# A change to a kernel

A Trainium2 kernel in raw Bass. Each change is traced through the code before it is run; then its result is given, and at the end why.

## The inputs

From the reference program:

~~~python
kernel_name = 'mk_flamingo_gated_d2_seqx_r4_841d1a'
~~~

The reference program's inputs, by name, type and shape:

~~~text
x: float32 [16, 256, 256]
ctx_1024: float32 [16, 77, 256]
g_xattn: float32 [2]
g_ffn: float32 [2]
L0_xattn_Wq: float32 [256, 256]
L0_xattn_bq: float32 [256]
L0_xattn_Wk: float32 [256, 16]
L0_xattn_bk: float32 [16]
L0_xattn_Wv: float32 [256, 16]
L0_xattn_bv: float32 [16]
L0_ffn_ln_gamma: float32 [256]
L0_ffn_ln_beta: float32 [256]
L0_ffn_mu: float32 [256, 16, 16]
L0_ffn_scale: float32 [1]
L0_ffn_w1: float32 [16, 256, 64]
L0_ffn_b1: float32 [16, 64]
L0_ffn_w2: float32 [16, 64, 256]
L0_ffn_b2: float32 [16, 256]
L1_xattn_w1: float32 [256, 1024]
L1_xattn_b1: float32 [1024]
L1_xattn_w2: float32 [1024, 256]
L1_xattn_b2: float32 [256]
L1_xattn_g1: float32 [256]
L1_xattn_beta1: float32 [256]
L1_xattn_g2: float32 [256]
L1_xattn_beta2: float32 [256]
L1_xattn_g3: float32 [256]
L1_xattn_beta3: float32 [256]
L1_ffn_gate_w: float32 [8, 256]
L1_ffn_W1: float32 [8, 384, 256]
L1_ffn_W2: float32 [8, 256, 192]
L1_ffn_Ws1: float32 [768, 256]
L1_ffn_Ws2: float32 [256, 384]
~~~

## The kernel

This version passes the check below. Parts that the changes do not touch are left out, as marked.

~~~python
from contextlib import ExitStack
import concourse.bass as bass
from concourse import mybir
F32 = mybir.dt.float32
F32R = mybir.dt.float32r
F16 = mybir.dt.float16
BF16 = mybir.dt.bfloat16
U32 = mybir.dt.uint32
ALU = mybir.AluOpType
ACT = mybir.ActivationFunctionType
AX = mybir.AxisListType
P = 128
NB, S, D = 16, 256, 256
TT = S // P
KD = D // P
# ... lines 16 to 19 left out
SLOTS = NE0 * NS0
# ... lines 21 to 31 left out
NBLK = NB * S // TB
BT = TB // P
# ... lines 34 to 36 left out
    def __init__(self, sem, per=1, step=1):
        self.sem, self.per, self.step = sem, per, step
def need(eng, sig, b, count=None):
    count = sig.per if count is None else count
    eng.wait_ge(sig.sem, (b * sig.per + count) * sig.step)
def alone(eng):
    eng.nop(nofuse=True)
def reuse(eng, sig, b, count=None):
    if isinstance(b, int) and b == 0:
        return
    count = sig.per if count is None else count
    eng.wait_ge(sig.sem, (b * sig.per + (count - sig.per)) * sig.step)
# ... lines 49 to 55 left out
def reuse2(eng, sig, b, count=None):
# ... lines 57 to 79 left out
class Kernel:
# ... lines 81 to 83 left out
    def sb(self, ctx, name, shape, dt=F32):
        return ctx.enter_context(self.nc.sbuf_tensor(name, shape, dt))
    def ps(self, ctx, name, shape, dt=F32):
        return ctx.enter_context(self.nc.psum_tensor(name, shape, dt))
    def sig(self, ctx, name, per=1, step=1):
        sem = ctx.enter_context(self.nc.semaphore(name))
        self.used.append(sem.num)
        return Signal(sem, per, step)
# ... lines 92 to 100 left out
    def build(self):
        nc = self.nc
        self.routes = nc.dram_tensor("routes", [NE1 * BT, P], F32, kind="Internal").ap()
        with ExitStack() as whole:
            self.X = self.sb(whole, "x_all", [P, NB, TT, D])
# ... lines 106 to 109 left out
            with ExitStack() as moe:
                self.CT = self.sb(moe, "combineT_all", [P, NB, TT, S])
                self.SL = self.sb(moe, "slots_all", [P, KD, NB, SLOTS])
# ... lines 113 to 124 left out
                    self.f2h = self.sb(mlp, "f_w2_hi", [P, FC, D], F32R)
                    self.f2l = self.sb(mlp, "f_w2_lo", [P, FC, D], F32R)
                    self.fb1 = self.sb(mlp, "f_b1", [P, FC])
                    self.rows = self.sb(mlp, "f_rows", [P, 7, D])
                    with ExitStack() as c:
                        self.phase_b(c)
                    with ExitStack() as c:
                        self.phase_c(c)
            self.clear_signals()
            with ExitStack() as c:
                self.phase_d(c)
    def stage_slot(self, n):
        return self.early[:, (n % SLOT) * CW:(n % SLOT + 1) * CW]
    def phase_a(self, c):
        nc, ins = self.nc, self.ins
        X, CT, SL, ident = self.X, self.CT, self.SL, self.ident
        sb = lambda n, s, d=F32: self.sb(c, n, s, d)
        sig = lambda n, per=1, step=1: self.sig(c, n, per, step)
        wq = sb("wq", [P, KD, D])
        wk = sb("wk", [P, KD, P])
        wv = sb("wv", [P, KD, P])
        bq = sb("bq", [P, KD])
        bk = sb("bk", [P, 1])
        bvt = sb("bv_gated", [P, G, HD])
        scale0 = sb("scale0", [P, 1])
        gam0 = sb("gamma0", [P, D])
        bet0 = sb("beta0", [P, D])
        ones = sb("ones", [P, P])
        gmask = sb("group_mask", [P, UG])
        mu = sb("mu", [P, KD, SLOTS])
        mu_sq = sb("mu_sq", [P, KD, SLOTS])
        mu_ss = sb("mu_ss", [P, KD])
        mu_rn = sb("mu_rn", [P, KD])
        mu_diag = sb("mu_diag", [P, KD, P])
        mu_unit = sb("mu_unit", [P, KD, SLOTS])
        ctxT = sb("ctx_turned", [P, KD, P])
        kT = sb("kT", [P, L])
        kblock = sb("kblock", [P, UG, L])
        vpart = sb("vpart_all", [L, NB, 3, HD + 1], BF16)
        vres = sb("vres", [L, 3, HD])
        z = sb("z", [P, TT, D])
        zT = sb("zT", [P, KD, S])
        qT = sb("qT", [P, KD, S])
        mx = sb("mx", [P, UG])
        prob = sb("prob", [P, 2, UG, L])
        prob2 = sb("prob_lo_hi", [P, 2, UG, L, 2], F16)
        probT = sb("probT", [L, G, G, G])
        exp_bias = sb("exp_bias", [P, 1])
        osum = sb("osum", [P, TT, G, HD + 1])
        orec = sb("orec", [P, TT, G])
        oprod = sb("oprod", [P, TT, G, HD])
        mv1 = sb("mv1", [P, TT, 2])
        bs1 = sb("bs1", [P, TT, 6])
        rs1 = sb("rs1", [P, TT])
        bs2 = sb("bs2", [P, TT, 6])
        mv2 = sb("mv2", [P, TT, 2])
        rs2 = sb("rs2", [P, TT])
        xg = sb("xg", [P, TT, D])
        xn = sb("xn", [P, TT, D])
        sq = sb("sq", [P, TT, D])
        ss = sb("ss", [P, TT])
        ru = sb("ru", [P, TT])
        xu = sb("xu", [P, TT, D])
        xuT = sb("xuT", [P, KD, S])
        negmax = sb("negmax", [P, 2, TT])
# ... lines 190 to 195 stand in the diff
        psS = self.ps(c, "ps_scores", [P, 2, 512])
        psT = self.ps(c, "ps_probT", [P, UG, P])
        psB = psT[:, UG // 2:UG, :].rearrange("p g q -> p (g q)")
        psR = self.ps(c, "ps_turned", [P, 512])
        psL = self.ps(c, "ps_logits", [P, 2, 256])
        psM = self.ps(c, "ps_logitsT", [P, 2, 256])
        const_in, mu_in, experts_in = sig("const_in", 1, 16), sig("mu_in", 1, 16), sig("experts_in", 1, 16)
        x_in, ctx_in = sig("x_in", 1, 16), sig("ctx_in", 1, 16)
        filled, id_done, gate_done, bv_done = sig("filled"), sig("id_done"), sig("gate_done"), sig("bv_done")
        mu_sq_done, mu_ss_mm, mu_ss_ev, mu_rn_done = sig("mu_sq_done"), sig("mu_ss_mm"), sig("mu_ss_ev"), sig("mu_rn_done")
        mu_diag_done, mu_bc_mm, mu_done = sig("mu_diag_done"), sig("mu_bc_mm"), sig("mu_done")
        v_out, kv_mm, kb_done, v_step = sig("v_out"), sig("kv_mm"), sig("kb_done"), sig("v_step", 5)
        st1, mv1_done, rs1_step, z_done = sig("st1"), sig("mv1_done"), sig("rs1_step", 2), sig("z_done")
        zt_mm, zt_ev, q_mm, q_ev = sig("zt_mm"), sig("zt_ev"), sig("q_mm"), sig("q_ev")
        sc_mm, mx_done, sub_done, exp_done = sig("sc_mm", 4), sig("mx_done", 4), sig("sub_done", 4), sig("exp_done", 4)
        hi_done, lo_done, pt_mm, pt_ev = sig("hi_done", 4), sig("lo_done", 4), sig("pt_mm", 4), sig("pt_ev", 4)
        pv_mm, osum_done = sig("pv_mm", 4), sig("osum_done", 4)
# ... lines 213 to 219 stand in the diff
        row = lambda ap, n: spread(ap.rearrange("(a d) -> a d", a=1), 0, n)
        const_loads = [
            (wq[:], ins["L0_xattn_Wq"].rearrange("(k p) f -> p k f", p=P)),
            (wk[:], ins["wk8"].rearrange("(k p) f -> p k f", p=P)),
            (wv[:, :, 0:HD], ins["L0_xattn_Wv"].rearrange("(k p) f -> p k f", p=P)),
            (bq[:], ins["bq_cols"]),
            (bk[:], ins["bk8"].rearrange("(p a) -> p a", a=1)),
            (bvt[:], spread(spread(ins["L0_xattn_bv"].rearrange("(a b d) -> a b d", a=1, b=1), 0, P), 1, G)),
            (scale0[:], row(ins["L0_ffn_scale"], P)),
            (gam0[:], row(ins["L0_ffn_ln_gamma"], P)),
            (bet0[:], row(ins["L0_ffn_ln_beta"], P)),
            (self.gates[:, 0:2], row(ins["g_xattn"], P)),
            (self.gates[:, 2:4], row(ins["g_ffn"], P)),
        ]
        expert_loads = [(self.w1, ins["w1_pairs"].rearrange("(k p) (q h) -> p k q h", p=P, h=P)),
                        (self.w2, ins["L0_ffn_w2"].rearrange("(q j) h d -> (j h) q d", j=2)),
                        (self.b1[:], ins["b1_cols"]), (self.b2[:], ins["b2_cols"])]
        block = c.enter_context(nc.Block())
        PRE, MID, OUT, MIX = range(4)
        def unit_steps(u):
# ... lines 240 to 246 stand in the diff
                 (MIX, "combine"), (OUT, "out_sum", 3), (MID, "high_part", 1), (MIX, "turn_comb"), (MIX, "dispatch"),
                 (MID, "scores", 2), (OUT, "out_rec"), (MIX, "normalise"), (MIX, "combineT_out"), (PRE, "kv"),
                 (MID, "low_part", 0), (MIX, "disp_scale"), (MID, "turn_p", 0), (MID, "row_max", 2),
                 (MIX, "turn_disp"), (OUT, "out_scale"), (MID, "low_part", 1), (MID, "scores_out", 2),
                 (PRE, "kv_move"), (MID, "probT_out", 0), (PRE, "turn_z"), (MIX, "disp_out"), (MID, "exps", 2),
                 (PRE, "zT_out"), (OUT, "x1"), (MID, "scores", 3), (OUT, "ln2_stats"), (MID, "high_part", 2),
                 (MID, "low_part", 2), (MID, "turn_p", 1), (MID, "row_max", 3), (OUT, "ln2_mean"),
                 (MIX, "slot_inputs"), (PRE, "queries"), (MID, "probT_act", 1), (MID, "scores_out", 3),
                 (MID, "exps", 3), (OUT, "ln2_center"), (PRE, "kv_out"), (MID, "high_part", 3), (OUT, "rstd2"),
                 (MID, "low_part", 3), (MID, "turn_p", 2), (PRE, "q_out"), (OUT, "ln2_scale"), (MIX, "comb_scale"),
                 (OUT, "squares"), (OUT, "runit"), (PRE, "add_bv"), (MID, "probT_out", 2), (MIX, "slots_out"),
                 (OUT, "unit"), (PRE, "v_parts")]
        @block.sync
        def _(sp):
            def load_x(b):
                sp.dma_start(at(X, b), ins["x"].rearrange("b (t p) d -> p b t d", p=P)[:, b] if isinstance(b, int)
                             else at(ins["x"].rearrange("b (t p) d -> p b t d", p=P), b)).then_inc(x_in.sem, 16)
            def load_ctx(b):
                reuse(sp, kv_mm, b)
                src = ins["ctxT"].rearrange("b (k p) l -> p b k l", p=P)
                sp.dma_start(ctxT[:, :, 0:L], at(src, b)).then_inc(ctx_in.sem, 16)
            sp.dma_start(mu[:], ins["L0_ffn_mu"].rearrange("(k p) e s -> p k (e s)", p=P)).then_inc(mu_in.sem, 16)
            load_x(0)
            sp.wait_ge(filled.sem, 1)
            load_ctx(0)
            for dst, src in const_loads[:len(const_loads) // 2]:
                sp.dma_start(dst, src).then_inc(const_in.sem, 16)
            with sp.Fori(1, NB) as b:
                sp.wait_ge(x_in.sem, b * 16)
                load_x(b)
                load_ctx(b)
            for dst, src in expert_loads:
                sp.dma_start(dst, src).then_inc(experts_in.sem, 16)
            sp.wait_ge(experts_in.sem, 16 * len(expert_loads))
        all_const = 16 * len(const_loads)
        def probT_part(eng, copy, b, u):
            need(eng, pt_mm, b, u + 1)
            if u < 2:
                reuse(eng, pv_mm, b)
            tile, g0 = u // 2, (u % 2) * UG
            dst = probT[:, tile * UG:(tile + 1) * UG, :, g0:g0 + UG].rearrange("k h t g -> k (h t) g")
            copy(dst, psT[0:L].rearrange("k g q -> k q g")).then_inc(pt_ev.sem, 1)
        @block.gpsimd
        def _(pool):
            pool.memset(ident[:], 0.0)
            pool.memset(gmask[:], 1.0)
            pool.memset(ones[:], 1.0)
            pool.memset(exp_bias[:], 6.0)
            pool.memset(self.minus_half[:], -0.5)
            pool.memset(wv[:, :, HD:P], 0.0)
            pool.memset(vpart[:, :, 0, HD:HD + 1], 1.0)
            pool.memset(vpart[:, :, 1:3, HD:HD + 1], 0.0)
            pool.memset(ctxT[:], 0.0).then_inc(filled.sem, 1)
            pool.wait_ge(filled.sem, 1)
            pool.affine_select(out=ident[:], in_=ident[:], compare_op=ALU.not_equal, fill=1.0, base=0,
                               pattern=[[-1, P]], channel_multiplier=1).then_inc(id_done.sem, 1)
            pool.affine_select(out=gmask[:], in_=gmask[:], compare_op=ALU.is_ge, fill=0.0, base=0,
                               pattern=[[-HD, UG]], channel_multiplier=1).then_inc(id_done.sem, 1)
            pool.wait_ge(id_done.sem, 2)
            pool.affine_select(out=gmask[:], in_=gmask[:], compare_op=ALU.is_ge, fill=0.0, base=HD - 1,
                               pattern=[[HD, UG]], channel_multiplier=-1).then_inc(id_done.sem, 1)
            pool.wait_ge(mu_ss_ev.sem, 1)
            pool.tensor_tensor(mu_rn[:], mu_ss[:], self.minus_half[:, 0:KD], ALU.pow).then_inc(mu_rn_done.sem, 1)
            pool.wait_ge(gate_done.sem, 1)
            pool.wait_ge(const_in.sem, all_const)
# ... lines 312 to 314 left out
            def rstd1(b):
# ... lines 316 to 320 left out
            def add_bv(b):
                need(pool, z_done, b)
                alone(pool)
                pool.tensor_tensor(at(X, b), at(X, b), spread(bvt[:].rearrange("p (a g) d -> p a (g d)", a=1), 1, TT),
# ... lines 325 to 349 left out
                pool.tensor_scalar(rs2[:], mv2[:, :, 1], 1.0 + LN_EPS, LN_EPS * LN_EPS, ALU.mult, ALU.add)\
                    .then_inc(rs2_step.sem, 1)
                need(pool, rs2_step, b, 1)
                pool.tensor_tensor(rs2[:], rs2[:], self.minus_half[:, 0:TT], ALU.pow).then_inc(rs2_step.sem, 1)
            def runit(b):
                need(pool, ss_done, b)
                reuse(pool, xu_done, b)
                alone(pool)
                pool.tensor_scalar(ru[:], ss[:], L2_EPS * L2_EPS, None, ALU.max).then_inc(ru_step.sem, 1)
                need(pool, ru_step, b, 1)
                pool.tensor_tensor(ru[:], ru[:], self.minus_half[:, 0:TT], ALU.pow).then_inc(ru_step.sem, 1)
            run(pool, order, dict(rstd1=rstd1, add_bv=add_bv, low_part=low_part, v_parts=v_parts, rstd2=rstd2, runit=runit), NB)
        @block.scalar
        def _(act):
            for dst, src in const_loads[len(const_loads) // 2:]:
                nc.scalar.dma_start(dst, src).then_inc(const_in.sem, 16)
            act.wait_ge(const_in.sem, all_const)
            act.activation(self.gates[:], self.gates[:], ACT.Tanh).then_inc(gate_done.sem, 1)
            act.wait_ge(filled.sem, 1)
            def zT_out(b):
                need(act, zt_mm, b)
                reuse(act, q_mm, b)
                act.copy(zT[:].rearrange("p k s -> p (k s)"), psA[:]).then_inc(zt_ev.sem, 1)
            def q_out(b):
                need(act, q_mm, b)
                reuse(act, sc_mm, b)
                for k in range(KD):
                    ins_ = act.activation(qT[:, k, :], psA[:, k * S:(k + 1) * S], ACT.Identity, bias=bq[:, k:k + 1])
                ins_.then_inc(q_ev.sem, 1)
            def kv_move(b):
                need(act, kv_mm, b)
                reuse(act, v_step, b)
                reuse(act, kb_done, b)
                act.copy(kT[:], psA[:, 0:L])
                act.copy(vres[:, 0, :], psA[0:L, P:P + HD]).then_inc(v_out.sem, 1)
            def high_part(b, u):
                need(act, exp_done, b, u + 1)
                if u < 2:
                    reuse(act, pt_mm, b, 3 + u)
                else:
                    need(act, pt_mm, b, u - 1)
                act.copy(prob2[:, u % 2, :, :, 1], prob[:, u % 2]).then_inc(hi_done.sem, 1)
            def probT_act(b, u):
                probT_part(act, act.copy, b, u)
            def unit(b):
                need(act, ru_step, b)
                reuse(act, xut_mm, b)
                for t in range(TT):
                    ins_ = act.mul(xu[:, t, :], xn[:, t, :], ru[:, t:t + 1])
                ins_.then_inc(xu_done.sem, 1)
            def disp_scale(b):
                need(act, rec_done, b)
                need(act, de_done, b)
                for t in range(TT):
                    ins_ = act.mul(dispT[:, t, :], dispT[:, t, :], erec[:, 1, t:t + 1])
                ins_.then_inc(dn_done.sem, 1)
            def exps(b, u):
                need(act, sub_done, b, u + 1)
                act.activation(prob[:, u % 2], prob[:, u % 2], ACT.Exp, scale=float(D) ** -0.5,
                               bias=exp_bias[:, 0:1]).then_inc(exp_done.sem, 1)
            def squares(b):
                need(act, xn_done, b)
                reuse(act, ss_done, b)
                reuse(act, ru_step, b, 1)
                for t in range(TT):
                    ins_ = act.activation(sq[:, t, :], xn[:, t, :], ACT.Square, accum_out=ss[:, t:t + 1])
# ... lines 416 to 423 stand in the diff
                reuse(act, rec_done, b, 1)
                for t in range(TT):
                    ins_ = act.activation(comb[:, t, :], psL[:, t, :], ACT.Exp, bias=negmax[:, 0, t:t + 1],
                                          accum_out=esum[:, 0, t:t + 1])
                ins_.then_inc(ce_done.sem, 1)
            def dispatch(b):
                need(act, nm_done, b, 2)
                reuse(act, dt_mm, b)
                reuse(act, rec_done, b, 2)
                for t in range(TT):
                    ins_ = act.activation(dispT[:, t, :], psM[:, t, :], ACT.Exp, bias=negmax[:, 1, t:t + 1],
                                          accum_out=esum[:, 1, t:t + 1])
                ins_.then_inc(de_done.sem, 1)
            def combineT_out(b):
                need(act, ct_mm, b)
                act.copy(at(CT, b), psR[:].rearrange("p (k s) -> p k s", k=TT)).then_inc(ct_ev.sem, 1)
            def disp_out(b):
                need(act, dt_mm, b)
                reuse(act, sl_mm, b)
                act.copy(disp[:].rearrange("p k s -> p (k s)"), psR[:]).then_inc(dt_ev.sem, 1)
            def slots_out(b):
                need(act, sl_mm, b)
                for k in range(KD):
                    dst = SL[:, k, b, :] if isinstance(b, int) else SL[:, k, bass.ds(b, 1), :].rearrange("p a s -> p (a s)")
                    ins_ = act.copy(dst, psL[:, k, :])
# ... lines 449 to 455 stand in the diff
            dve.wait_ge(mu_in.sem, 16)
            dve.tensor_tensor(mu_sq[:], mu[:], mu[:], ALU.mult).then_inc(mu_sq_done.sem, 1)
            dve.wait_ge(mu_ss_mm.sem, 1)
            dve.tensor_scalar(mu_ss[:], psA[:].rearrange("p (k s) -> p k s", k=KD)[:, :, 0], L2_EPS * L2_EPS, None, ALU.max)\
               .then_inc(mu_ss_ev.sem, 1)
            dve.wait_ge(mu_rn_done.sem, 1)
            dve.wait_ge(id_done.sem, 3)
            for k in range(KD):
                last = dve.tensor_scalar(mu_diag[:, k, :], ident[:], mu_rn[:, k:k + 1], None, ALU.mult)
            last.then_inc(mu_diag_done.sem, 1)
            dve.wait_ge(mu_bc_mm.sem, 1)
            dve.wait_ge(const_in.sem, all_const)
            dve.scalar_tensor_tensor(out=mu_unit[:], in0=mu[:], scalar=scale0[:, 0:1],
                                     in1=spread(psB[:, 0:SLOTS].rearrange("p (a s) -> p a s", a=1), 1, KD), op0=ALU.mult, op1=ALU.mult)\
               .then_inc(mu_done.sem, 1)
            def kv_out(b):
                need(dve, v_out, b)
                reuse(dve, sc_mm, b)
                dve.scalar_tensor_tensor(out=kblock[:], in0=spread(kT[:].rearrange("p (a l) -> p a l", a=1), 1, UG),
                                         scalar=bk[:, 0:1], in1=spread(gmask[:].rearrange("p (g a) -> p g a", a=1), 2, L),
                                         op0=ALU.add, op1=ALU.mult).then_inc(kb_done.sem, 1)
            def stats(b, src, bs, st, readers):
                reuse(dve, readers, b)
                alone(dve)
                for t in range(TT):
                    last = dve.bn_stats(bs[:, t, :], src[:, t, :])
                last.then_inc(st.sem, 1)
            def aggregate(b, bs, mv, st, done):
                need(dve, st, b)
                alone(dve)
                for t in range(TT):
                    last = dve.bn_aggr(mv[:, t, :], bs[:, t, :])
                last.then_inc(done.sem, 1)
            def ln1_stats(b):
                need(dve, x_in, b)
                stats(b, at(X, b), bs1, st1, z_done)
            def ln1_mean(b):
                aggregate(b, bs1, mv1, st1, mv1_done)
            def ln1_apply(b):
                need(dve, rs1_step, b)
                reuse(dve, zt_mm, b)
                x = at(X, b)
                for t in range(TT):
                    last = dve.tensor_scalar(z[:, t, :], x[:, t, :], mv1[:, t, 0:1], rs1[:, t:t + 1], ALU.subtract, ALU.mult)
                last.then_inc(z_done.sem, 1)
            score_groups = psS[:, :, 0:UG // 2 * L].rearrange("p c (g l) -> p c g l", l=L)
            def row_max(b, u):
                need(dve, sc_mm, b, u + 1)
                dve.tensor_reduce(mx[:].rearrange("p (c g) -> p c g", c=2), score_groups, AX.X, ALU.max)\
                   .then_inc(mx_done.sem, 1)
            def scores_out(b, u):
                need(dve, mx_done, b, u + 1)
                if u < 2:
                    reuse(dve, lo_done, b, 3 + u)
                else:
                    need(dve, lo_done, b, u - 1)
                dve.tensor_tensor(prob[:, u % 2].rearrange("p (c g) l -> p c g l", c=2), score_groups,
                                  spread(mx[:].rearrange("p (c g a) -> p c g a", c=2, a=1), 3, L),
                                  ALU.subtract).then_inc(sub_done.sem, 1)
            def probT_out(b, u):
                probT_part(dve, dve.tensor_copy, b, u)
            def out_sum(b, w):
                need(dve, pv_mm, b, w + 1)
                bank = (psA, psB)[w % 2]
                dve.tensor_reduce(osum[:, w // 2, (w % 2) * 8:(w % 2) * 8 + 8, :],
                                  bank[:, 0:8 * 3 * (HD + 1)].rearrange("p (h c d) -> p h d c", h=8, c=3),
                                  AX.X, ALU.add).then_inc(osum_done.sem, 1)
            def out_rec(b):
                need(dve, osum_done, b)
                dve.reciprocal(orec[:], osum[:, :, :, HD]).then_inc(o_step.sem, 1)
            def out_scale(b):
                need(dve, o_step, b, 1)
                dve.scalar_tensor_tensor(out=oprod[:].rearrange("p t g d -> p (t g) d"),
                                         in0=osum[:, :, :, 0:HD].rearrange("p t g d -> p (t g) d"), scalar=self.gates[:, 0:1],
                                         in1=spread(orec[:].rearrange("p t (g a) -> p (t g) a", a=1), 2, HD),
                                         op0=ALU.mult, op1=ALU.mult).then_inc(o_step.sem, 1)
            def x1(b):
                need(dve, o_step, b, 2)
                need(dve, xb_done, b)
                dve.tensor_tensor(at(X, b), at(X, b), oprod[:].rearrange("p t g d -> p t (g d)"), ALU.add).then_inc(x1_done.sem, 1)
            def ln2_stats(b):
                need(dve, x1_done, b)
                stats(b, at(X, b), bs2, st2, xn_done)
            def ln2_mean(b):
                aggregate(b, bs2, mv2, st2, mv2_done)
            def ln2_center(b):
                x = at(X, b)
                need(dve, mv2_done, b)
                for t in range(TT):
                    last = dve.scalar_tensor_tensor(out=xg[:, t, :], in0=x[:, t, :], scalar=mv2[:, t, 0:1], in1=gam0[:],
                                                    op0=ALU.subtract, op1=ALU.mult)
                last.then_inc(xg_done.sem, 1)
            def ln2_scale(b):
                need(dve, rs2_step, b)
                need(dve, xg_done, b)
                reuse(dve, sl_mm, b)
                reuse(dve, ss_done, b)
                for t in range(TT):
                    last = dve.scalar_tensor_tensor(out=xn[:, t, :], in0=xg[:, t, :], scalar=rs2[:, t:t + 1], in1=bet0[:],
# ... lines 555 to 563 stand in the diff
                dve.tensor_reduce(negmax[:, 1, :], psM[:], AX.X, ALU.max, negate=True).then_inc(nm_done.sem, 1)
            def normalise(b):
                need(dve, ce_done, b)
                dve.reciprocal(erec[:, 0, :], esum[:, 0, :]).then_inc(rec_done.sem, 1)
                need(dve, de_done, b)
                dve.reciprocal(erec[:, 1, :], esum[:, 1, :]).then_inc(rec_done.sem, 1)
            def comb_scale(b):
                need(dve, rec_done, b)
                dve.tensor_scalar(at2(self.rcomb, b), erec[:, 0, :], self.gates[:, 2:3], None, ALU.mult)
            run(dve, order, dict(kv_out=kv_out, ln1_stats=ln1_stats, ln1_apply=ln1_apply, row_max=row_max, scores_out=scores_out,
                                 probT_out=probT_out, out_sum=out_sum, x1=x1, out_rec=out_rec, out_scale=out_scale, ln1_mean=ln1_mean, ln2_mean=ln2_mean,
                                 neg_maxT=neg_maxT, comb_scale=comb_scale, ln2_stats=ln2_stats, ln2_center=ln2_center, ln2_scale=ln2_scale,
                                 neg_max=neg_max, normalise=normalise), NB)
        @block.tensor
        def _(pe):
            def mm(out, lhsT, rhs, start=True, stop=True):
                return pe.matmul(out, lhsT, rhs, start=start, stop=stop)
            pe.wait_ge(filled.sem, 1)
            pe.wait_ge(mu_sq_done.sem, 1)
            for h in range(KD):
                for k in range(KD):
                    last = mm(psA[:, h * 256:h * 256 + P], mu_sq[:, k, h * P:(h + 1) * P], ones[:], k == 0, k == KD - 1)
            last.then_inc(mu_ss_mm.sem, 1)
            pe.wait_ge(mu_diag_done.sem, 1)
            for h in range(KD):
                last = mm(psB[:, h * P:(h + 1) * P], ones[:], mu_diag[:, h, :])
            last.then_inc(mu_bc_mm.sem, 1)
            pe.wait_ge(mu_done.sem, 1)
            pe.wait_ge(const_in.sem, all_const)
            def turn4(dst, src):
                for k in range(2):
                    for t in range(2):
                        last = pe.transpose(dst[:, k * S + t * P:k * S + (t + 1) * P], src[:, t, k * P:(k + 1) * P], ident[:])
                return last
            def kv(b):
                need(pe, ctx_in, b)
                reuse2(pe, osum_done, b)
                for k in range(KD):
                    mm(psA[:, 0:P], wk[:, k, :], ctxT[:, k, :], k == 0, k == KD - 1)
                for k in range(KD):
                    last = mm(psA[:, P:2 * P], ctxT[:, k, :], wv[:, k, :], k == 0, k == KD - 1)
                last.then_inc(kv_mm.sem, 1)
            def turn_z(b):
                need(pe, z_done, b)
                need(pe, v_out, b)
                turn4(psA, z).then_inc(zt_mm.sem, 1)
            def queries(b):
                need(pe, zt_ev, b)
                for m in range(KD):
                    for k in range(KD):
                        last = mm(psA[:, m * S:(m + 1) * S], wq[:, k, m * P:(m + 1) * P], zT[:, k, :], k == 0, k == KD - 1)
                last.then_inc(q_mm.sem, 1)
            def scores(b, u):
                tile, chunk = u // 2, u % 2
                if u == 0:
                    need(pe, q_ev, b)
                    need(pe, kb_done, b)
                    reuse(pe, sub_done, b)
                else:
                    need(pe, sub_done, b, u)
                for h in range(2):
                    last = mm(psS[:, h, 0:UG // 2 * L], qT[:, chunk, tile * P:(tile + 1) * P],
                              kblock[:, h * UG // 2:(h + 1) * UG // 2, :].rearrange("p g l -> p (g l)"))
                last.then_inc(sc_mm.sem, 1)
            def turn_p(b, u):
                need(pe, lo_done, b, u + 1)
                if u == 0:
                    reuse(pe, pt_ev, b)
                    reuse(pe, osum_done, b)
                else:
                    need(pe, pt_ev, b, u)
                pairs = prob2[:, u % 2].rearrange("p g l two -> p g (l two)").bitcast(F32)
                for g in range(UG):
                    last = pe.transpose(psT[0:L, g, :], pairs[:, g, :], ident[:])
                last.then_inc(pt_mm.sem, 1)
            def values(b, w):
                tile, half = w // 2, w % 2
                bank = (psA, psB)[half]
                if w == 0:
                    need(pe, pt_ev, b)
                    need(pe, v_step, b)
                if w >= 2:
                    need(pe, osum_done, b, w - 1)
                both = probT[:].rearrange("k h t g -> k h (t g)").bitcast(F16)\
                               .rearrange("k h (q two) -> k h q two", two=2)
                W = 3 * (HD + 1)
                rhs = at(vpart, b).rearrange("k c d -> k (c d)")
                for h in range(8):
                    for part in (1, 0):
                        last = mm(bank[:, h * W:(h + 1) * W], both[:, half * 8 + h, tile * P:(tile + 1) * P, part], rhs,
                                  part == 1, part == 0)
                last.then_inc(pv_mm.sem, 1)
            def turn_xu(b):
                need(pe, xu_done, b)
                reuse(pe, dt_ev, b)
                turn4(psR, xu).then_inc(xut_mm.sem, 1)
            def logits(b):
                need(pe, xut_ev, b)
                reuse(pe, sl_ev, b)
                for t in range(TT):
                    for k in range(KD):
# ... lines 665 to 676 stand in the diff
            def turn_disp(b):
                need(pe, dn_done, b)
                need(pe, ct_ev, b)
                turn4(psR, dispT).then_inc(dt_mm.sem, 1)
            def slot_inputs(b):
                need(pe, dt_ev, b)
                need(pe, ce_done, b)
                for k in range(KD):
                    for t in range(TT):
                        last = mm(psL[:, k, :], xn[:, t, k * P:(k + 1) * P], disp[:, t, :], t == 0, t == TT - 1)
                last.then_inc(sl_mm.sem, 1)
            run(pe, order, dict(kv=kv, turn_z=turn_z, queries=queries, scores=scores, turn_p=turn_p, values=values,
                                turn_xu=turn_xu, logits=logits, logitsT=logitsT, turn_comb=turn_comb, turn_disp=turn_disp,
                                slot_inputs=slot_inputs), NB)
    def phase_b(self, c):
        nc, ins, SL = self.nc, self.ins, self.SL
        sb = lambda n, s, d=F32: self.sb(c, n, s, d)
        sig = lambda n, per=1, step=1: self.sig(c, n, per, step)
        w1, w2, b1, b2 = self.w1, self.w2, self.b1, self.b2
        wst = sb("f_w_stage", [P, 2, FF])
        hT = [sb(f"e_hT{j}", [P, NB * NS0]) for j in range(2)]
        psH = [self.ps(c, f"ps_hidden{j}", [P, 512]) for j in range(2)]
        psO = [self.ps(c, f"ps_slot_out{j}", [P, KD, NB, NS0]) for j in range(2)]
        zero_done = sig("e_zero_done")
        wst_in, wh_done, wl_done, rows_in = sig("wst_in", 1, 16), sig("wh_done"), sig("wl_done"), sig("rows_in", 1, 16)
        h_mm, h_ev, o_mm, o_ev = sig("e_h_mm"), sig("e_h_ev"), sig("e_o_mm"), sig("e_o_ev")
        row = lambda ap: spread(ap.rearrange("(a d) -> a d", a=1), 0, P)
        names = ["L1_xattn_g1", "L1_xattn_beta1", "L1_xattn_g2", "L1_xattn_beta2", "L1_xattn_g3", "L1_xattn_beta3", "L1_xattn_b2"]
        row_loads = [(self.rows[:, n, :], row(ins[name])) for n, name in enumerate(names)] + [(self.fb1[:], ins["fb1_cols"])]
        w1v = ins["L1_xattn_w1"].rearrange("(k p) f -> p k f", p=P)
        w2v = ins["L1_xattn_w2"].rearrange("(c p) d -> p c d", p=P)
        stages = [(w1v[:, k], self.f1h[:, k], self.f1l[:, k]) for k in range(KD)] \
            + [(w2v[:, h:h + FC // 2], self.f2h[:, h:h + FC // 2], self.f2l[:, h:h + FC // 2]) for h in (0, FC // 2)]
        def stage(n, src):
            view = wst[:, n % 2]
            return view.rearrange("p (c d) -> p c d", d=D) if len(src.shape) == 3 else view
        block = c.enter_context(nc.Block())
        @block.sync
        def _(sp):
            for n, (src, _, _) in enumerate(stages):
                if n >= 2:
                    sp.wait_ge(wl_done.sem, n - 1)
                if n >= 1:
                    sp.wait_ge(wst_in.sem, 16 * n)
                sp.dma_start(stage(n, src), src).then_inc(wst_in.sem, 16)
            for dst, src in row_loads:
                sp.dma_start(dst, src).then_inc(rows_in.sem, 16)
            sp.wait_ge(rows_in.sem, 16 * len(row_loads))
        @block.scalar
        def _(act):
            for e in range(NE0):
                if e % 4 == 2:
                    n = e // 4
                    act.wait_ge(wst_in.sem, 16 * (n + 1))
                    act.copy(stages[n][1], stage(n, stages[n][0])).then_inc(wh_done.sem, 1)
                j, rows = e % 2, slice(e % 2 * H0, e % 2 * H0 + H0)
                if e < 2:
                    act.wait_ge(zero_done.sem, 1)
                else:
                    act.wait_ge(o_mm.sem, e - 1)
                act.wait_ge(h_mm.sem, e + 1)
                act.activation(hT[j][rows, :], psH[j][rows, 0:NB * NS0], ACT.Gelu, bias=b1[rows, e // 2:e // 2 + 1])\
                   .then_inc(h_ev.sem, 1)
        @block.vector
        def _(dve):
            dve.memset(hT[0][:], 0.0)
# ... lines 743 to 775 left out
    def phase_c(self, c):
        nc, ins = self.nc, self.ins
        X, CT, SL, ident = self.X, self.CT, self.SL, self.ident
        sb = lambda n, s, d=F32: self.sb(c, n, s, d)
        sig = lambda n, per=1, step=1: self.sig(c, n, per, step)
# ... lines 781 to 787 left out
        slT = sb("slT", [P, KD, SLOTS])
# ... lines 789 to 912 left out
        def _(act):
            act.wait_ge(bias_done.sem, 1)
            flat = lambda t_: t_[:].rearrange("p k s -> p (k s)")
            def so_out(b):
                need(act, so_mm, b)
                reuse(act, mix_mm, b)
                act.copy(flat(so), psT[:]).then_inc(so_ev.sem, 1)
            def yT_out(b):
                need(act, yt_mm, b)
                reuse(act, sa_mm, b)
                act.copy(flat(yT), psT[:]).then_inc(yt_ev.sem, 1)
            def y1T_out(b):
                need(act, y1t_mm, b)
                reuse(act, ca_mm, b)
                act.copy(flat(y1T), psT2[:]).then_inc(y1t_ev.sem, 1)
            def pcT_out(b):
                need(act, pct_mm, b)
                reuse(act, cao_mm, b)
                act.copy(pcT[:], psT2[0:L, 0:TT * P]).then_inc(pct_ev.sem, 1)
            def y2_hi(b):
# ... lines 933 to 935 left out
                act.copy(flat(y2h), psT2[:]).then_inc(y2h_ev.sem, 1)
            def y0(b):
                l, x = lns["l3"], at(X, b)
# ... lines 939 to 970 left out
        def _(dve):
# ... lines 972 to 1002 left out
            def x2(b):
                need(dve, mix_mm, b)
                x, rc = at(X, b), at2(self.rcomb, b)
# ... lines 1006 to 1009 left out
            def stats_3(b):
                need(dve, x2_done, b)
                stats("l3", b, at(X, b))
# ... lines 1013 to 1033 left out
            def ca_max(b):
                need(dve, ca_mm, b)
                reuse(dve, cm_done, b)
                dve.tensor_reduce(small["cmax"][:], psC[:, 0:2 * P].rearrange("p (t l) -> p t l", t=TT)[:, :, 0:L], AX.X,
# ... lines 1038 to 1072 left out
            def x3(b):
                x = at(X, b)
# ... lines 1075 to 1111 left out
        def _(pe):
            def mm(out, lhsT, rhs, start=True, stop=True):
                return pe.matmul(out, lhsT, rhs, start=start, stop=stop)
# ... lines 1115 to 1118 left out
            def turn4(dst, src):
                for k in range(2):
                    for t in range(2):
                        last = pe.transpose(dst[:, k * S + t * P:k * S + (t + 1) * P], src[:, t, k * P:(k + 1) * P], ident[:])
                return last
            def slot_outputs(b):
# ... lines 1125 to 1127 left out
                turn4(psT, SL[:, :, b, :] if isinstance(b, int) else slT).then_inc(so_mm.sem, 1)
            def mix(b):
# ... lines 1130 to 1132 left out
                for t in range(TT):
                    for k in range(TT):
                        last = mm(psO[:, t * D:(t + 1) * D], weights[:, k, t * P:(t + 1) * P], so[:, k, :], k == 0, k == TT - 1)
                last.then_inc(mix_mm.sem, 1)
            def turn_y(b):
                need(pe, lns["l3"]["done"], b)
                turn4(psT, y).then_inc(yt_mm.sem, 1)
            def sa_scores(b):
                need(pe, yt_ev, b)
                reuse(pe, sa_exp, b)
                for k in range(KD):
                    mm(psS[:, 0:S], yT[:, k, 0:P], yT[:, k, :], k == 0, k == KD - 1)
                for k in range(KD):
                    last = mm(psS[:, S:S + P], yT[:, k, P:S], yT[:, k, P:S], k == 0, k == KD - 1)
                last.then_inc(sa_mm.sem, 1)
            def sa_out(b):
                need(pe, sa_mask, b)
                need(pe, x2_done, b)
                mm(psO[:, 0:YW], E[:, 0, :], y[:, 0, :])
                mm(psT[:, 0:YW], E[:, 1, :], y[:, 0, :], True, False)
                mm(psT[:, 0:YW], E[:, 2, :], y[:, 1, :], False, True).then_inc(sao_mm.sem, 1)
            def turn_y1(b):
                need(pe, lns["la"]["done"], b)
                reuse(pe, y2l_ev, b)
                turn4(psT2, y1).then_inc(y1t_mm.sem, 1)
            def ca_scores(b):
# ... lines 1159 to 1161 left out
                for t in range(TT):
                    for k in range(KD):
                        last = mm(psC[:, t * P:(t + 1) * P], y1T[:, k, t * P:(t + 1) * P], ctxT[:, k, :], k == 0, k == KD - 1)
# ... lines 1165 to 1170 left out
            def ca_out(b):
                need(pe, pct_ev, b)
                for t in range(TT):
                    last = mm(psC[:, t * D:(t + 1) * D], pcT[:, t * P:(t + 1) * P], ctx[:])
                last.then_inc(cao_mm.sem, 1)
            def turn_y2(b):
                need(pe, lns["lb"]["done"], b)
                turn4(psT2, y2).then_inc(y2t_mm.sem, 1)
# ... lines 1179 to 1205 left out
    def phase_d(self, c):
        nc, ins, ident = self.nc, self.ins, self.ident
        sb = lambda n, s, d=F32: self.sb(c, n, s, d)
        sig = lambda n, per=1, step=1: self.sig(c, n, per, step)
        X = self.X[:].rearrange("p (j a) t d -> p j (a t) d", j=NBLK)
# ... lines 1211 to 1235 left out
        psR = self.ps(c, "m_router", [P, BT, P])
# ... lines 1237 to 1291 left out
        def _(act):
# ... lines 1293 to 1297 left out
            def weights_hi(n):
                if n >= SLOT:
                    act.wait_ge(st_in[(n - SLOT) % 2].sem, ((n - SLOT) // 2 + 1) * 16)
                act.copy(wh[:, n, :], self.stage_slot(n)).then_inc(hi_done.sem, 1)
            def zT_out(b, k):
# ... lines 1303 to 1306 left out
                act.copy(zf[:, k, :], psT[:]).then_inc(zt_ev.sem, 1)
# ... lines 1308 to 1310 left out
            def wdT_out(b):
                need(act, wdt_mm, b)
                reuse(act, wd_out, b)
                act.copy(wdT[:], psR[0:BT * NE1, 0, :]).then_inc(wdt_ev.sem, 1)
            def z_hi(b):
                need(act, zt_ev, b)
                reuse(act, yg_mm, b)
                act.copy(zh[:], zf[:]).then_inc(zh_done.sem, 1)
# ... lines 1319 to 1325 left out
            def hidden_hi(b, n):
# ... lines 1327 to 1331 left out
                act.copy(hh[:, n % 3, :], hf[:, n % 2, :]).then_inc(hh_done.sem, 1)
# ... lines 1333 to 1361 left out
        def _(dve):
# ... lines 1363 to 1368 left out
            def stats(b):
                x = at(X, b)
# ... lines 1371 to 1380 left out
            def apply(b):
                x = at(X, b)
# ... lines 1383 to 1387 left out
            def top_two(b):
                need(dve, r_mm, b)
                alone(dve)
                for t in range(BT):
                    last = dve.max(top[:, t, :], psR[:, t, 0:NE1])
# ... lines 1393 to 1395 left out
                for t in range(BT):
                    last = dve.max_index(idx[:, t, :], top[:, t, :], psR[:, t, 0:NE1])
# ... lines 1398 to 1401 left out
            def route(b):
                need(dve, texp, b)
                dve.tensor_reduce(tsum[:], topd[:], AX.X, ALU.add).then_inc(r_step.sem, 1)
# ... lines 1405 to 1440 left out
            def result(b):
                x = at(X, b)
# ... lines 1443 to 1476 left out
        def _(pe):
# ... lines 1478 to 1491 left out
            def route(b):
                need(pe, zt_ev, b)
                reuse(pe, wdt_ev, b)
                for t in range(BT):
                    for k in range(KD):
                        last = pe.matmul(psR[:, t, :], zf[:, k, t * P:(t + 1) * P], router[:, k, :], start=(k == 0), stop=(k == KD - 1))
                last.then_inc(r_mm.sem, 1)
            def turn_w(b):
                need(pe, r_step, b, 6)
                need(pe, top_done, b)
                pe.transpose(psR[:, 0, :], wd[:], ident[:]).then_inc(wdt_mm.sem, 1)
# ... lines 1503 to 1582 left out
~~~

## The check

Each version is built for the chip and then run in the instruction-level simulator with its race detector on. The run must end, and the outputs must be finite and agree with the reference within bounds. A version can fail by a data race, a semaphore race, a deadlock, NaN or inf, wrong values, a read of memory that it has not written, or a refusal by the build. The simulator fills memory that was never written with NaN and refuses most reads of bytes that still belong to an earlier tile. The race detector takes semaphore waits and drains, with what follows from them, as order. Queue order serves between TensorE's matmuls and transposes, except in the row-tile case below; on another engine it does not order a compute instruction's write after an earlier compute instruction's read, whatever the distance. It also counts as data races, when nothing orders them, two engines on one PSUM bank and 32-partition quadrant, reads included; two matmuls from different row tiles of one tiling mode into one bank and quadrant; and two Pool instructions in which different Q7 cores both read or both write the same 16 partitions, the cores being counted from each operand's start partition. A wait on an engine's compute instruction covers its earlier compute instructions. Most reads of SBUF or PSUM bytes last written under another tensor's name are refused, padding included.

## Change 1, to the kernel above

~~~diff
--- before.py
+++ after.py
@@ -190,6 +190,7 @@
         esum = sb("esum", [P, 2, TT])
         erec = sb("erec", [P, 2, TT])
         comb = sb("comb", [P, TT, SLOTS])
+        lg = sb("logits_kept", [P, TT, SLOTS])
         dispT = sb("dispT", [P, TT, S])
         disp = sb("disp", [P, TT, SLOTS])
         psA = self.ps(c, "ps_small_a", [P, 512])
@@ -213,7 +214,7 @@
         xb_done, o_step, x1_done = sig("xb_done"), sig("o_step", 2), sig("x1_done")
         st2, mv2_done, rs2_step, xg_done, xn_done = sig("st2"), sig("mv2_done"), sig("rs2_step", 2), sig("xg_done"), sig("xn_done")
         ss_done, ru_step, xu_done = sig("ss_done"), sig("ru_step", 2), sig("xu_done")
-        xut_mm, xut_ev, lg_mm, lt_mm = sig("xut_mm"), sig("xut_ev"), sig("lg_mm"), sig("lt_mm")
+        xut_mm, xut_ev, lg_mm, lg_ev, lt_mm = sig("xut_mm"), sig("xut_ev"), sig("lg_mm"), sig("lg_ev"), sig("lt_mm")
         nm_done, ce_done, de_done = sig("nm_done", 2), sig("ce_done"), sig("de_done")
         rec_done, dn_done = sig("rec_done", 2), sig("dn_done")
         ct_mm, ct_ev, dt_mm, dt_ev, sl_mm, sl_ev = sig("ct_mm"), sig("ct_ev"), sig("dt_mm"), sig("dt_ev"), sig("sl_mm"), sig("sl_ev")
@@ -240,7 +241,7 @@
             return [(MID, "scores_out", u), (MID, "exps", u), (MID, "high_part", u), (MID, "low_part", u)]
         order = [(MID, "scores", 0), (OUT, "turn_p", 3), (MID, "row_max", 0), (OUT, "probT_act", 3),
                  (MID, "scores_out", 0), (PRE, "ln1_stats"), (MIX, "turn_xu"), (PRE, "ln1_mean"), (MID, "scores", 1),
-                 (MID, "row_max", 1), (OUT, "values", 0), (MIX, "xuT_out"), (MIX, "logits"), (PRE, "rstd1"),
+                 (MID, "row_max", 1), (OUT, "values", 0), (MIX, "xuT_out"), (MIX, "logits"), (MIX, "logits_out"), (PRE, "rstd1"),
                  (OUT, "values", 1), (MIX, "logitsT"), (OUT, "out_sum", 0), (OUT, "values", 2), (MID, "exps", 0),
                  (MID, "scores_out", 1), (MID, "high_part", 0), (MIX, "neg_max"), (OUT, "out_sum", 1),
                  (PRE, "ln1_apply"), (MIX, "neg_maxT"), (MID, "exps", 1), (OUT, "values", 3), (OUT, "out_sum", 2),
@@ -416,8 +417,12 @@
                 ins_.then_inc(ss_done.sem, 1)
             def xuT_out(b):
                 need(act, xut_mm, b)
+                reuse(act, lg_mm, b)
+                act.copy(xuT[:].rearrange("p k s -> p (k s)"), psR[:]).then_inc(xut_ev.sem, 1)
+            def logits_out(b):
+                need(act, lg_mm, b)
                 reuse(act, lt_mm, b)
-                act.copy(xuT[:].rearrange("p k s -> p (k s)"), psR[:]).then_inc(xut_ev.sem, 1)
+                act.copy(lg[:].rearrange("p t s -> p (t s)"), psL[:].rearrange("p t s -> p (t s)")).then_inc(lg_ev.sem, 1)
             def combine(b):
                 need(act, nm_done, b, 1)
                 reuse(act, ct_mm, b)
@@ -449,7 +454,7 @@
                 ins_.then_inc(sl_ev.sem, 1)
             run(act, order, dict(kv_move=kv_move, zT_out=zT_out, q_out=q_out, exps=exps, probT_act=probT_act, unit=unit, disp_scale=disp_scale,
                                  high_part=high_part, squares=squares,
-                                 xuT_out=xuT_out, combine=combine, dispatch=dispatch, combineT_out=combineT_out,
+                                 xuT_out=xuT_out, logits_out=logits_out, combine=combine, dispatch=dispatch, combineT_out=combineT_out,
                                  disp_out=disp_out, slots_out=slots_out), NB)
         @block.vector
         def _(dve):
@@ -555,9 +560,9 @@
                                                     op0=ALU.mult, op1=ALU.add)
                 last.then_inc(xn_done.sem, 1)
             def neg_max(b):
-                need(dve, lg_mm, b)
+                need(dve, lg_ev, b)
                 reuse(dve, ce_done, b)
-                dve.tensor_reduce(negmax[:, 0, :], psL[:], AX.X, ALU.max, negate=True).then_inc(nm_done.sem, 1)
+                dve.tensor_reduce(negmax[:, 0, :], lg[:], AX.X, ALU.max, negate=True).then_inc(nm_done.sem, 1)
             def neg_maxT(b):
                 need(dve, lt_mm, b)
                 reuse(dve, de_done, b)
@@ -665,12 +670,9 @@
                         last = mm(psL[:, t, :], xuT[:, k, t * P:(t + 1) * P], mu_unit[:, k, :], k == 0, k == KD - 1)
                 last.then_inc(lg_mm.sem, 1)
             def logitsT(b):
-                need(pe, xut_ev, b)
+                need(pe, lg_ev, b)
                 reuse(pe, de_done, b)
-                for h in range(2):
-                    for k in range(KD):
-                        last = mm(psM[:, h, :], mu_unit[:, k, h * P:(h + 1) * P], xuT[:, k, :], k == 0, k == KD - 1)
-                last.then_inc(lt_mm.sem, 1)
+                turn4(psM[:].rearrange("p h n -> p (h n)"), lg).then_inc(lt_mm.sem, 1)
             def turn_comb(b):
                 need(pe, ce_done, b)
                 turn4(psR, comb).then_inc(ct_mm.sem, 1)
~~~

### Trace

1. The diff, hunk by hunk:
 - New SBUF tensor `lg`, [P, TT, SLOTS] fp32, which is 2×256×4 = 2048 bytes per partition.
 - New semaphore `lg_ev`, per 1, step 1.
 - New order entry `(MIX, "logits_out")` directly after `(MIX, "logits")`.
 - `xuT_out` swaps `reuse(act, lt_mm, b)` for `reuse(act, lg_mm, b)`. A new ACT function `logits_out` copies `psL` to `lg`.
 - `logits_out` enters the ACT dictionary.
 - `neg_max` waits on `lg_ev` and reduces `lg` instead of `psL`.
 - `logitsT` waits on `lg_ev` instead of `xut_ev`. It fills `psM` with four transposes of `lg` instead of eight matmuls on `xuT`.

2. Declarations. The unpacking has five names and five `sig` calls. `sig` appends each semaphore to `self.used`, so `lg_ev` joins the list like its neighbours. The space growth is 2 KiB, and the total cannot be formed because `early` and others are in left-out lines. PSUM allocation is unchanged.

3. Shapes. `psL` is [P, 2, 256] with TT = 2. `SLOTS` is 256, since `psR` (512 columns) is copied flat into `disp` [P, KD, SLOTS]. The copy `lg[:].rearrange("p t s -> p (t s)")` from flat `psL` is 512 to 512 elements. ACT may read PSUM and write SBUF. `psL` takes 2 KiB, one bank.

4. Does the transpose give the layout that the matmuls gave? The old code put slot half h by token n into `psM[:, h, n]`. `turn4` writes `dst[:, k * S + t * P:k * S + (t + 1) * P]` from `src[:, t, k * P:(k + 1) * P]`. With k=1, t=0, columns 256..383 hold `lg[:, 0, 128:256]` turned: partition = slot−128, column = token 0..127. That is `psM[:, 1, 0:128]`. With k=0, t=1, columns 128..255 hold slots 0..127 for tokens 128..255. The layout matches, and so do the values, because both are the same dot products of `xuT` and `mu_unit`.

5. Operand legality of `pe.transpose` on `lg`: input fp32 in SBUF, output fp32 in PSUM, `ident` [128,128] in SBUF. Each transpose writes 128 columns of one 2 KiB bank. The Trainium skill's PSUM page says that four 128×128 transposes packed in one bank are fine even if each clears `has_written`, since nothing accumulates. All span the full array, so there are no row tiles. `turn4` is defined in the PE block before `logitsT`.

6. First write of `lg` before first read. For b=0, `logits_out` does `need(act, lg_mm, 0)`, so lg_mm ≥ 1, then writes all 512 columns and raises `lg_ev` to 1. `neg_max(0)` and `logitsT(0)` wait lg_ev ≥ 1. For b=15 they wait for 16, which is exactly the sixteenth increment. The only incrementer is ACT, once per trip.

7. Can `logits_out(b)` overwrite `lg` while a reader of trip b−1 is active? There are two readers. For PE, `reuse(act, lt_mm, b)` waits lt_mm ≥ b, so at b=7 logitsT(0..6) have finished. For DVE, `logits_out` itself has no wait. However, `combine(6)` sits earlier on the ACT queue and carries `need(act, nm_done, b, 1)`, i.e. 6·2+1 = 13, which is the increment of `neg_max(6)` (DVE increments 2 per trip, neg_max first). That ACT wait orders the read before the later write.

8. Is `xuT` safe with its wait changed? Its readers were `logits` and `logitsT`; now only `logits` remains. `reuse(act, lg_mm, b)` waits lg_mm ≥ b, covering logits(b−1). The moved `lt_mm` wait leaves no `xuT` reader uncovered.

9. Removed `need(pe, xut_ev, b)` in `logitsT`: PE no longer reads `xuT` there, and `logits(b)` still waits on it. The `psR` side is separate: `turn_comb` overwrites `psR` after `need(pe, ce_done, b)`. ACT's `combine(b)` follows `xuT_out(b)`, so that wait covers the read.

10. PSUM bank `psL`. ACT now reads it twice: `logits_out`, then `combine`. Could PE write it meanwhile? `slot_inputs(b)` needs `ce_done`, raised by `combine(b)`, which also covers the earlier `logits_out(b)`. `logits(b+1)` waits `sl_ev` from `slots_out(b)`, later still on ACT. DVE no longer touches this bank, so no DVE/ACT pair exists there.

11. PSUM bank `psM`. PE writes after `reuse(pe, de_done, b)`. That wait covers `dispatch(b−1)`, which itself waited for nm_done count 2, the `neg_maxT(b−1)` read. `neg_maxT(b)` waits `lt_mm`, and `dispatch(b)` waits `nm_done` 2. No overlap is left on this bank.

12. Cycle check around the new ACT stall. ACT runs `probT_act` 3, `xuT_out`, `logits_out`, then `exps` 0. PE runs `turn_p` 3, `turn_xu`, `scores` 1, `values` 0, `logits`, `values` 1, `logitsT`.
 - `scores` 1 needs `sub_done` 1 from DVE `scores_out` 0, whose `lo_done` wait is for the previous trip.
 - `values` 0 needs `pt_ev`, whose last part is ACT's `probT_act` 3, ahead of `logits_out`.
 - `logits` needs `xut_ev`, also ahead, and last trip's `sl_ev`.
 So `lg_mm` arrives without anything queued behind `logits_out`. PE then waits for `lg_ev`. DVE's `neg_max` comes after `out_sum` 0, which needs only `values` 0, and after `scores_out` 1, fed by `scores` 1. `logits_out(b)`'s `lt_mm` wait is for the previous trip. No cycle forms.

13. `negmax[:, 0, :]` keeps `reuse(dve, ce_done, b)`, and the reduction over `lg` yields the same negative maxima that `combine` needs against `psL`. `run` itself is in left-out lines; the printed lists and dictionaries agree by name.

14. Weighing. No fault follows from the printed lines. The riskiest new access is the rewriting of `lg` while DVE may still read it. It is closed by `need(act, nm_done, b, 1)` in the preceding `combine`, with `reuse(act, lt_mm, b)` closing the PE side. What remains open is the unseen space total and `run`. The forecast is that the version passes.

Verdict before the run: it passes the check (chance of passing: 91 in 100).

### Result

The version passed the check. It also gave the right result on a Trainium2 chip.

## Why change 1 passed

A near version failed with a data race:

~~~text
PsumBankConflict: PSUM bank conflict (core 0): Activation READ(ps_logits) and the earlier DVE READ(ps_logits) both use PSUM bank 6, partitions 0-31, and nothing orders them: the earlier instruction is DVE instruction #71 and engine Activation is only synchronized with DVE instructions through #63.
Prior Instruction I-980 : DVE TensorReduce wait:S[lg_mm]>=1 out=[dt.float32@negmax_set:[[4, 128], [1, 2]]] in=[dt.float32@ps_logits_set:[[512, 128], [256, 2], [1, 256]]] op=AluOpType.max axis=AxisListType.X negate=True  update:S[nm_done]++1
[cut]
~~~

From that version to this one:

~~~diff
--- before.py
+++ after.py
@@ -561,7 +561,7 @@
                 last.then_inc(xn_done.sem, 1)
             def neg_max(b):
-                need(dve, lg_mm, b)
+                need(dve, lg_ev, b)
                 reuse(dve, ce_done, b)
-                dve.tensor_reduce(negmax[:, 0, :], psL[:], AX.X, ALU.max, negate=True).then_inc(nm_done.sem, 1)
+                dve.tensor_reduce(negmax[:, 0, :], lg[:], AX.X, ALU.max, negate=True).then_inc(nm_done.sem, 1)
             def neg_maxT(b):
                 need(dve, lt_mm, b)
~~~

The place most easily broken is the `psL` bank just after `logits`. The added `logits_out` reads it on ACT after `need(act, lg_mm, b)`. In the near version `neg_max` kept `need(dve, lg_mm, b)` and its read of `psL[:]`, so one `lg_mm` increment released both engines with nothing between them.

The message names that DVE read: a TensorReduce with `wait:S[lg_mm]>=1`, against an Activation read of `ps_logits` in bank 6. The ACT instruction is cut. It is likely `logits_out`, because `combine` waits on `nm_done`.

The rule is that two engines may not use one PSUM bank and quadrant unordered, reads included. The Trainium skill's PSUM page states it, and the message applies it.

In this version `neg_max` reads `lg` in SBUF after `need(dve, lg_ev, b)`, so DVE no longer touches `psL` in the loop. The kernel before the change also had DVE and ACT both reading `psL`, but there the only ACT read of the logits was in `combine`, ordered behind `neg_max` by `need(act, nm_done, b, 1)`.

Rewriting `lg` is closed too: `reuse(act, lt_mm, b)` covers PE, and the previous trip's `nm_done` wait in `combine` covers DVE.

The trace in hindsight. The forecast was right. Step 10 decided it with "DVE no longer touches this bank"; steps 6 and 7 add the order on `lg`.

Three details are false. Step 1's "instead of eight matmuls": the old loops, two `h` by two `k`, give four. Step 3's "`disp` [P, KD, SLOTS]": it is declared [P, TT, SLOTS]; both factors are 2, so 256 stands. Step 10's "ACT now reads it twice": `logits_out`, `combine` and `slots_out` make three reading functions, and the step itself cites the third later.

Step 2's open space total and step 13's unseen `run` rested on left-out lines. The build and the pass settle them for the simulator; the chip gave the right result.

To carry over. When a copy of a PSUM bank is added on one engine, check every other engine that still reads that bank on the same producer's semaphore. Move such a reader to the SBUF copy and the copy's semaphore, or order the two, because unordered reads collide as well.
